# A change to a kernel

A Trainium2 kernel in raw Bass. Each change is traced through the code before it is run; then its result is given, and at the end why.

## The inputs

From the reference program:

~~~python
kernel_name = 'mk_dlrm_tower_d1_rec_r8_2b71e3'
~~~

The reference program's inputs, by name, type and shape:

~~~text
r_dense_features: float32 [2048, 128]
ids: int32 [2048, 26]
tbl_0: float32 [1000, 128]
tbl_1: float32 [1000, 128]
tbl_2: float32 [125000, 128]
tbl_3: float32 [1250, 128]
tbl_4: float32 [1000, 128]
tbl_5: float32 [12500, 128]
tbl_6: float32 [12500, 128]
tbl_7: float32 [12500, 128]
tbl_8: float32 [1000, 128]
tbl_9: float32 [1000, 128]
tbl_10: float32 [1000, 128]
tbl_11: float32 [12500, 128]
tbl_12: float32 [1000, 128]
tbl_13: float32 [1250, 128]
tbl_14: float32 [12500, 128]
tbl_15: float32 [12500, 128]
tbl_16: float32 [1000, 128]
tbl_17: float32 [1250, 128]
tbl_18: float32 [12500, 128]
tbl_19: float32 [1000, 128]
tbl_20: float32 [12500, 128]
tbl_21: float32 [1000, 128]
tbl_22: float32 [12500, 128]
tbl_23: float32 [1250, 128]
tbl_24: float32 [1000, 128]
tbl_25: float32 [1000, 128]
W_top1: float32 [607, 512]
b_top1: float32 [512]
W_top2: float32 [512, 256]
b_top2: float32 [256]
W_top3: float32 [256, 1]
~~~

## The kernel

This version passes the check below.

~~~python
import concourse.bass as bass
from concourse import mybir
from concourse.alu_op_type import AluOpType as ALU
from contextlib import ExitStack
import itertools
B, F, D = 2048, 26, 128
ROWS = [1000, 1000, 125000, 1250, 1000, 12500, 12500, 12500, 1000, 1000, 1000, 12500, 1000,
        1250, 12500, 12500, 1000, 1250, 12500, 1000, 12500, 1000, 12500, 1250, 1000, 1000]
N1, N2 = 512, 256
P = 128
NF = F + 1
SMALL = min(ROWS)
LOOKUPS = (12, 11, 11, 11)
NO = min(LOOKUPS)
ONEHOT = [f for f in range(F) if ROWS[f] == SMALL][:max(LOOKUPS)]
GATHERED = [f for f in range(F) if f not in ONEHOT]
CH = 256
TILES = CH // P
NCH = B // CH
BOTH = 2 * CH
NPAIR = NCH // 2
Q = 4
NI = NF
QS = CH // Q
PACK = 2
TILE = P // (Q // PACK)
ALONE = len(GATHERED) // 2
UNITS = 2 * ALONE + 1
UNIT = [GATHERED[2 * u:2 * u + 2] for u in range(ALONE)]
ODD = ONEHOT[NO]
RING = 6
RPP = 8
TP = SMALL // RPP
PARTS = 4
PROWS = RPP // PARTS
PLACES = 3
IDSLOTS = 6
RAWS = 8
GPU = 8
GUNITS = QS // GPU
NJ = NF - 1
PAIRS = NF * (NF - 1) // 2
DIST = NF // 2
ZC = -(-PAIRS // P)
ZR = PAIRS // ZC
ZI = ZR // DIST
LAYER2 = 4
FIRST = ("i0 s0 i1 s1 l0 c0 i2 s2 l1 c1 i3 s3 r0 l2 c2 i4 s4 r1 l3 c3 i5 s5 r2 l4 c4 s6 i6 r3 l5 c5 s7 i7 r4 "
         "l6 c6 s8 i8 r5 l7 c7 s9 i9 r6 f l8 c8 s10 i10 l9 c9 s11 i11 r8 l10 c10 r9 j0 l11 c11 e0 e1 e2 e3 r10 j1 "
         "e4 e5 g j2 e6 e7 r11 j3 j4 j5")
SECOND = ("l0 q12 l1 q13 q14 d0 d1 d2 d3 d4 d5 d6 c0 d7 c1 o0 r0 o1 o2 r1 o3 r2 o4 "
          "l2 c2 r3 i6 l3 c3 r4 i7 l4 c4 r5 i8 l5 c5 i9 l6 c6 r6 i10 l7 c7 r7 f l8 c8 r8 l9 c9 r9 l10 c10 r10 "
          "j0 m0 g m1 e0 e1 r11 e2 e3 e4 e5 e6 e7 r12 m2 j1 m3 r13 j2 j3 m4 r14 j4 j5")
LEAD = "l0 l1 r0 o0 o1 r1 d0 d1 d2 d3 d4 d5 d6 c0 d7 c1 r2 o2 r3 o3 o4 r4 "
THIRD = (LEAD + "l2 c2 l3 c3 r5 i6 l4 c4 r6 i7 l5 c5 i8 r7 f l6 c6 i9 l7 c7 r8 i10 l8 c8 r9 l9 c9 l10 c10 r10 "
         "j0 m0 g m1 r11 e0 e1 e2 e3 r12 e4 e5 e6 e7 r13 m2 j1 m3 r14 j2 j3 m4 j4 j5")
LAST = (LEAD + "l2 c2 l3 c3 r5 i6 l4 c4 r6 i7 l5 c5 i8 r7 f l6 c6 i9 l7 c7 r8 i10 l8 c8 r9 l9 c9 r10 g l10 c10 r11 "
        "m0 m1 r12 e0 e1 e2 e3 r13 e4 e5 e6 e7 r14")
TAIL = "k2 d0 d1 d2 d3 d4 d5 d6 d7 k3 k4 o0 o1 o2 o3 o4 m0 m1 m2 m3 m4"
ORDER = [FIRST, SECOND, THIRD, LAST, TAIL]
WEIGHT_DMAS = ZC + 6
DMA = 16
def steps(order):
    return [(step[0], int(step[1:] or 0)) for step in order.split()]
def looked(j):
    return sum(LOOKUPS[:j])
def unit_no(j, u):
    return UNITS * j - (j > 0) + u - (j == 0 and u > ALONE)
def pair(row):
    i, d = divmod(row, DIST)
    if i == NF - 1:
        return NJ - DIST + d, NF - 1
    i, j = divmod(i * (NJ + 1) + d + 1, NJ)
    return min(i, j), max(i, j)
assert sorted(pair(row) for row in range(PAIRS)) == [(a, b) for a in range(NF) for b in range(a + 1, NF)]
Z_DMAS = ZC + 2
def dlrm_tower(nc, dense_t, dense_f, idx, ids_t, tables, w1, b1, w2, b2, w3, y):
    fp32, fp32r, i32, i16 = mybir.dt.float32, mybir.dt.float32r, mybir.dt.int32, mybir.dt.int16
    ACT = mybir.ActivationFunctionType
    dots_dram = nc.dram_tensor("dots_scratch", (2, NI * (NJ + 1), CH), fp32, kind="Internal").ap()
    ctx = ExitStack()
    with ctx:
        def sb(name, shape, dt):
            return ctx.enter_context(nc.sbuf_tensor(name, shape, dt))
        def ps(name, shape, dt):
            return ctx.enter_context(nc.psum_tensor(name, shape, dt))
        def sem(name):
            return ctx.enter_context(nc.semaphore(name))
        feat = sb("feat", [P, 2, CH, NF], fp32)
        table_hi = sb("table_hi", [P, NO + 1, RPP * D], fp32r)
        table_lo = sb("table_lo", [P, NO + 1, RPP * D], fp32r)
        onehot = sb("onehot", [P, PLACES, PROWS, BOTH], fp32r)
        ids_bc = sb("ids_bc", [P, IDSLOTS, BOTH], i16)
        rows = sb("rows", [P, RING, 2, TILES, D], fp32)
        dense_sb = sb("dense_sb", [P, CH], fp32)
        idx_sb = sb("idx_sb", [P, 2, UNITS * 2 * TILES], i32)
        dots = sb("dots", [P, PACK * NJ * QS], fp32)
        zt = sb("zt", [P, ZC + 1, CH], fp32)
        w1_sb = sb("w1_sb", [P, ZC + 1, N1], fp32)
        w2_sb = sb("w2_sb", [P, N1 // P, N2], fp32)
        w3_sb = sb("w3_sb", [P, N2], fp32)
        b1_sb = sb("b1_sb", [P, N1 // P], fp32)
        b2_sb = sb("b2_sb", [P, N2], fp32)
        h1 = sb("h1", [P, N1 // P, CH], fp32)
        h2 = sb("h2", [P, TILES, N2], fp32)
        y_sb = sb("y_sb", [P, B // P], fp32)
        row_i = sb("row_i", [P, 1], i32)
        row_f = sb("row_f", [P, 1], fp32)
        ident = sb("ident", [P, P], fp32)
        diag = h1[:, 2, 0:P].bitcast(i32)
        w1_dense2 = h1[:, 0:2, :].rearrange("p a b -> p (a b)")
        def raw_table(u):
            slot = u % RAWS
            if slot < 3:
                return dots[:, slot * RPP * D:(slot + 1) * RPP * D]
            if slot == 3:
                return zt[:].rearrange("p c b -> p (c b)")
            if slot == 4:
                return h1[:].rearrange("p c b -> p (c b)")
            if slot == 7:
                return w2_sb[:].rearrange("p c n -> p (c n)")
            return w1_sb[:, 2 * (slot - 5):2 * (slot - 4), :].rearrange("p c n -> p (c n)")
        tr_ps = ps("tr_ps", [P, 2, 2, CH], fp32)
        oh_ps = ps("oh_ps", [P, 2, BOTH], fp32)
        dot_ps = ps("dot_ps", [P, 2, 512], fp32)
        mlp_ps = ps("mlp_ps", [P, 2, 512], fp32)
        idx_loaded = [sem(f"idx_loaded{p}") for p in range(2)]
        ids_loaded = [sem(f"ids_loaded{s}") for s in range(IDSLOTS)]
        rows_loaded = [sem(f"rows_loaded{s}") for s in range(RING)]
        dense_loaded = sem("dense_loaded")
        table_loaded = [sem(f"table_loaded{u}") for u in range(NO + 1)]
        dense_out = sem("dense_out")
        weights_loaded = sem("weights_loaded")
        iotas_made = sem("iotas_made")
        ids_shifted = sem("ids_shifted")
        row_f_made = sem("row_f_made")
        ident_made = sem("ident_made")
        hi_made = sem("hi_made")
        lo_made = sem("lo_made")
        w1_summed = sem("w1_summed")
        onehot_made = sem("onehot_made")
        onehot_read = sem("onehot_read")
        transposed = sem("transposed")
        transposed_out = sem("transposed_out")
        looked_up_out = sem("looked_up_out")
        dots_done = sem("dots_done")
        dots_out_act = sem("dots_out_act")
        dots_out_dve = sem("dots_out_dve")
        dots_stored = sem("dots_stored")
        z_loaded = [sem(f"z_loaded{p}") for p in range(2)]
        l1_done = sem("l1_done")
        h1_made = sem("h1_made")
        l2_done = sem("l2_done")
        h2_made = sem("h2_made")
        y_made = sem("y_made")
        y_stored = sem("y_stored")
        def onehot_part(m, part):
            return onehot[0:TP, (PARTS * m + part) % PLACES]
        def feat_view(par, fs):
            v = feat[:, par].rearrange("p b f -> p f b")
            return v[:, fs[0] + 1:fs[-1] + 2:max(fs[-1] - fs[0], 1)]
        def unit_view(u):
            if u == ALONE:
                return feat[:, :, :, ODD + 1]
            return feat_view(int(u > ALONE), UNIT[u % (ALONE + 1)])
        def spare(a, b):
            return feat[:, 0].rearrange("p b f -> p (b f)")[:, a:b]
        def z_of(n):
            if n >= NCH - 2:
                z = n - (NCH - 2)
                return spare(z * (ZC + 1) * CH, (z + 1) * (ZC + 1) * CH).rearrange("p (c b) -> p c b", b=CH)
            return zt[:]
        def dots_of(n):
            if n == NCH - 1:
                return spare(2 * (ZC + 1) * CH, 2 * (ZC + 1) * CH + PACK * NJ * QS)
            return dots[:]
        def dot_rows(t):
            return slice(TILE * t, TILE * t + PACK * NI)
        def dot_copy(n, v, t):
            dst = dots_of(n)[dot_rows(t)].rearrange("p (x g) -> p x g", g=QS)[:, :, v * GPU:(v + 1) * GPU]
            src = dot_ps[dot_rows(t), v % 2, 0:GPU * PACK * NJ].rearrange("p (g x) -> p x g", g=GPU)
            return dst, src
        block = ctx.enter_context(nc.Block())
        @block.sync
        def _(sp):
            def load_idx(j):
                if j >= 2:
                    sp.wait_ge(transposed, unit_no(j - 1, 0))
                sp.dma_start(idx_sb[:, j % 2, :], idx[j]).then_inc(idx_loaded[j % 2], DMA)
            def load_ids(m):
                if m >= IDSLOTS:
                    sp.wait_ge(onehot_made, PARTS * (m - IDSLOTS + 1))
                sp.dma_start(ids_bc[:, m % IDSLOTS, :], ids_t[m:m + 1, :].broadcast_to([P, BOTH])
                             ).then_inc(ids_loaded[m % IDSLOTS], DMA)
            def load_dense(n):
                if n:
                    sp.wait_ge(dense_out, n)
                sp.dma_start(dense_sb[:], dense_f[n]).then_inc(dense_loaded, DMA)
            def load_table(u):
                raw = raw_table(u)
                src = tables[ONEHOT[u]].rearrange("(r c) d -> r (c d)", c=RPP)
                if u >= RAWS:
                    sp.wait_ge(lo_made, u - RAWS + 1)
                if u == 4:
                    sp.wait_ge(ident_made, 1)
                sp.dma_start(raw[0:120], src[0:120]).then_inc(table_loaded[u], DMA)
                sp.dma_start(raw[120:TP], src[120:TP]).then_inc(table_loaded[u], DMA)
            def store_products(n):
                sp.wait_ge(dots_out_act, GUNITS * (n + 1))
                sp.wait_ge(dots_out_dve, GUNITS * (n + 1))
                products = dots_dram[n % 2, 0:NI * NJ, :].rearrange("(i j) b -> i j b", j=NJ)
                for q in range(Q):
                    row = TILE * (q // PACK) + NI * (q % PACK)
                    own = dots_of(n)[row:row + NI].rearrange("p (k j g) -> p k j g", k=PACK, j=NJ)
                    sp.dma_start(products[:, :, q * QS:(q + 1) * QS], own[:, q % PACK]).then_inc(dots_stored, DMA)
            def make_z(n):
                z = z_of(n)
                loaded = z_loaded[n % 2]
                if 0 < n < NCH - 2:
                    sp.wait_ge(l1_done, N1 // P * n)
                sp.dma_start(z[:, ZC, :], dense_t[n]).then_inc(loaded, DMA)
                sp.wait_ge(dots_stored, Q * DMA * (n + 1))
                for c in range(ZC):
                    i0, m = c * ZI, min(ZI, NF - 1 - c * ZI)
                    runs = dots_dram[n % 2, i0 * (NJ + 1) + 1:(i0 + m) * (NJ + 1) + 1, :]
                    sp.dma_start(z[0:m * DIST, c, :],
                                 runs.rearrange("(i d) b -> i d b", d=NJ + 1)[:, 0:DIST, :]
                                 ).then_inc(loaded, DMA)
                sp.dma_start(z[ZR - DIST:ZR, ZC - 1, :], dots_dram[n % 2, NI * NJ - DIST:NI * NJ, :]
                             ).then_inc(loaded, DMA)
            load_idx(0)
            for u in range(IDSLOTS):
                load_ids(u)
                load_table(u)
            for u in range(IDSLOTS, RAWS):
                load_table(u)
            load_dense(0)
            load_idx(1)
            for u in range(RAWS, NO + 1):
                load_table(u)
                load_ids(u - RAWS + IDSLOTS)
            for u in range(NO + 1 - RAWS + IDSLOTS, NO + 1):
                load_ids(u)
            load_dense(1)
            for u in range(3):
                load_ids(looked(1) + u)
            sp.wait_ge(lo_made, RAWS)
            for c in range(ZC):
                sp.dma_start(w1_sb[0:ZR, c, :], w1[D + c * ZR:D + (c + 1) * ZR, :]).then_inc(weights_loaded, DMA)
            sp.dma_start(w1_sb[:, ZC, :], w1[0:D, :]).then_inc(weights_loaded, DMA)
            sp.dma_start(w1_dense2, w1[D + PAIRS:, :]).then_inc(weights_loaded, DMA)
            sp.dma_start(w2_sb[:], w2.rearrange("(c p) n -> p c n", p=P)).then_inc(weights_loaded, DMA)
            sp.dma_start(w3_sb[:], w3.broadcast_to([P, N2])).then_inc(weights_loaded, DMA)
            sp.dma_start(b1_sb[:], b1).then_inc(weights_loaded, DMA)
            sp.dma_start(b2_sb[:], b2.broadcast_to([P, N2])).then_inc(weights_loaded, DMA)
            for j in range(NPAIR):
                n = 2 * j
                if j:
                    store_products(n - 1)
                    for u in range(IDSLOTS, NO - 2):
                        load_ids(looked(j) + u)
                    make_z(n - 1)
                    for u in range(NO - 2, NO):
                        load_ids(looked(j) + u)
                    load_dense(n + 1)
                if j < NPAIR - 1:
                    for u in range(0 if j else 3, IDSLOTS):
                        load_ids(looked(j + 1) + u)
                store_products(n)
                make_z(n)
                if j < NPAIR - 1:
                    load_dense(n + 2)
                if j < NPAIR - 2:
                    load_idx(j + 2)
            store_products(NCH - 1)
            make_z(NCH - 1)
            sp.wait_ge(y_made, TILES * NCH)
            sp.dma_start(y, y_sb[:]).then_inc(y_stored, DMA)
            sp.wait_ge(y_stored, DMA)
        @block.gpsimd
        def _(pool):
            nc.gpsimd.iota(row_i[:], [[1, 1]], base=0, channel_multiplier=-RPP)
            nc.gpsimd.iota(diag, [[1, P]], base=0, channel_multiplier=-1).then_inc(iotas_made, 1)
            for j, u in itertools.product(range(NPAIR), range(UNITS)):
                if j == 0 and u == ALONE:
                    continue
                i = unit_no(j, u)
                if u == 0:
                    pool.wait_ge(idx_loaded[j % 2], DMA * (j // 2 + 1))
                if i >= RING:
                    pool.wait_ge(transposed, i - RING + 1)
                for k in range(2):
                    f = ODD if u == ALONE else UNIT[u % (ALONE + 1)][k]
                    for t in range(TILES):
                        x = (2 * u + k) * TILES + t
                        nc.gpsimd.indirect_dma_start(
                            rows[:, i % RING, k, t, :], None, tables[f],
                            bass.IndirectOffsetOnAxis(ap=idx_sb[:, j % 2, x:x + 1], axis=0),
                        ).then_inc(rows_loaded[i % RING], DMA)
        @block.scalar
        def _(act):
            def split_hi(u):
                act.wait_ge(table_loaded[u], 2 * DMA)
                nc.scalar.activation(table_hi[0:TP, u, :], raw_table(u)[0:TP], ACT.Copy).then_inc(hi_made, 1)
            def shift_ids(m):
                act.wait_ge(ids_loaded[m % IDSLOTS], DMA * (m // IDSLOTS + 1))
                ids = ids_bc[:, m % IDSLOTS, :]
                nc.scalar.activation(ids, ids, ACT.Identity, bias=row_f[:, 0:1]).then_inc(ids_shifted, 1)
            def dense_to_feat(n):
                act.wait_ge(dense_loaded, DMA * (n + 1))
                nc.scalar.activation(feat_view(n % 2, [-1])[:, 0], dense_sb[:], ACT.Copy).then_inc(dense_out, 1)
            def transposed_to_feat(j, u):
                i = unit_no(j, u)
                act.wait_ge(transposed, i + 1)
                nc.scalar.activation(unit_view(u), tr_ps[:, i % 2], ACT.Copy).then_inc(transposed_out, 1)
            def looked_up_to_feat(j, u):
                m = looked(j) + u
                act.wait_ge(onehot_read, PARTS * (m + 1))
                if j:
                    act.wait_ge(dots_done, 2 * j * GUNITS)
                both = feat[:, :, :, ONEHOT[u] + 1]
                nc.scalar.activation(both, oh_ps[:, m % 2, :].rearrange("p (c b) -> p c b", c=2), ACT.Copy
                                     ).then_inc(looked_up_out, 1)
            def dots_to_sbuf(n, v):
                act.wait_ge(dots_done, n * GUNITS + v + 1)
                if v == 0 and 0 < n < NCH - 1:
                    act.wait_ge(dots_stored, Q * DMA * n)
                nc.scalar.activation(*dot_copy(n, v, 0), ACT.Copy).then_inc(dots_out_act, 1)
            def relu1(n, x):
                if n == 0 and x == 0:
                    act.wait_ge(weights_loaded, WEIGHT_DMAS * DMA)
                    act.wait_ge(w1_summed, 1)
                act.wait_ge(l1_done, n * (N1 // P) + x + 1)
                nc.scalar.activation(h1[:, x, :], mlp_ps[:, x % 2, 0:CH], ACT.Relu,
                                     bias=b1_sb[:, x:x + 1]).then_inc(h1_made, 1)
            act.wait_ge(iotas_made, 1)
            nc.scalar.activation(row_f[:], row_i[:], ACT.Copy).then_inc(row_f_made, 1)
            act.wait_ge(row_f_made, 1)
            for j in range(NPAIR + 1):
                n = 2 * j
                for kind, x in steps(ORDER[j]):
                    if kind == "i":
                        shift_ids(looked(j) + x)
                    if kind == "j":
                        shift_ids(looked(j + 1) + x)
                    if kind == "s":
                        split_hi(x)
                    if kind == "c":
                        looked_up_to_feat(j, x)
                    if kind == "r":
                        transposed_to_feat(j, x)
                    if kind == "q":
                        transposed_to_feat(j - 1, x)
                    if kind == "f":
                        dense_to_feat(n)
                    if kind == "g":
                        dense_to_feat(n + 1)
                    if kind == "d":
                        dots_to_sbuf(n - 1, x)
                    if kind == "e":
                        dots_to_sbuf(n, x)
                    if kind in "kom" and x < LAYER2:
                        relu1(n - 3 + "kom".index(kind), x)
        @block.vector
        def _(dve):
            dve.wait_ge(iotas_made, 1)
            nc.vector.tensor_scalar(ident[:], diag, 0.0, None, ALU.is_equal).then_inc(ident_made, 1)
            def split_lo(u):
                dve.wait_ge(hi_made, u + 1)
                nc.vector.tensor_tensor(table_lo[0:TP, u, :], raw_table(u)[0:TP],
                                        table_hi[0:TP, u, :].bitcast(fp32), ALU.subtract).then_inc(lo_made, 1)
            def make_part(m, part):
                if part == 0:
                    dve.wait_ge(ids_shifted, m + 1)
                if PARTS * m + part >= PLACES:
                    dve.wait_ge(onehot_read, PARTS * m + part + 1 - PLACES)
                for c in range(PROWS):
                    last = nc.vector.tensor_scalar(onehot_part(m, part)[:, c, :], ids_bc[0:TP, m % IDSLOTS, :],
                                                   float(part * PROWS + c), None, ALU.is_equal)
                last.then_inc(onehot_made, 1)
            def dots_to_sbuf(n):
                for v in range(GUNITS):
                    dve.wait_ge(dots_done, n * GUNITS + v + 1)
                    if v == 0 and 0 < n < NCH - 1:
                        dve.wait_ge(dots_stored, Q * DMA * n)
                    nc.vector.tensor_copy(*dot_copy(n, v, 1)).then_inc(dots_out_dve, 1)
            def layer3(n):
                if n:
                    dve.wait_ge(y_made, n * TILES)
                for t in range(TILES):
                    dve.wait_ge(l2_done, n * TILES + t + 1)
                    nc.vector.tensor_tensor(h2[:, t, :], mlp_ps[:, t, 0:N2], b2_sb[:], ALU.add).then_inc(h2_made, 1)
                for t in range(TILES):
                    dve.wait_ge(h2_made, n * TILES + t + 1)
                    nc.vector.scalar_tensor_tensor(h2[:, t, :], h2[:, t, :], 0.0, w3_sb[:], ALU.max, ALU.mult,
                                                   accum_out=y_sb[:, n * TILES + t:n * TILES + t + 1]
                                                   ).then_inc(y_made, 1)
            for u in range(NO + 1):
                split_lo(u)
                for part in range(PARTS):
                    make_part(u, part)
            dve.wait_ge(weights_loaded, WEIGHT_DMAS * DMA)
            nc.vector.tensor_tensor(w1_sb[:, ZC, :], w1_sb[:, ZC, :], w1_dense2, ALU.add).then_inc(w1_summed, 1)
            for j in range(NPAIR):
                n = 2 * j
                if j:
                    for i in range(PLACES, 2 * PARTS + PLACES):
                        make_part(looked(j) + i // PARTS, i % PARTS)
                    dots_to_sbuf(n - 1)
                    layer3(n - 2)
                    for i in range(2 * PARTS + PLACES, NO * PARTS):
                        make_part(looked(j) + i // PARTS, i % PARTS)
                if j < NPAIR - 1:
                    for i in range(PLACES):
                        make_part(looked(j + 1) + i // PARTS, i % PARTS)
                dots_to_sbuf(n)
                if 0 < j < NPAIR - 1:
                    layer3(n - 1)
            dots_to_sbuf(NCH - 1)
            for n in range(NCH - 3, NCH):
                layer3(n)
        @block.tensor
        def _(pe):
            def transposes(j, u):
                i = unit_no(j, u)
                pe.wait_ge(rows_loaded[i % RING], DMA * TILES * 2 * (i // RING + 1))
                if i == 0:
                    pe.wait_ge(ident_made, 1)
                if i >= 2:
                    pe.wait_ge(transposed_out, i - 1)
                for k in range(2):
                    for t in range(TILES):
                        last = nc.tensor.transpose(tr_ps[:, i % 2, k, t * P:(t + 1) * P], rows[:, i % RING, k, t, :],
                                                   ident[:])
                last.then_inc(transposed, 1)
            def lookup(j, u):
                m = looked(j) + u
                if j == 0:
                    pe.wait_ge(hi_made, u + 1)
                    pe.wait_ge(lo_made, u + 1)
                if m >= 2:
                    pe.wait_ge(looked_up_out, m - 1)
                for part in range(PARTS):
                    pe.wait_ge(onehot_made, PARTS * m + part + 1)
                    for table in (table_hi, table_lo):
                        for c in range(PROWS):
                            row = part * PROWS + c
                            last = nc.tensor.matmul(oh_ps[:, m % 2, :], table[0:TP, u, row * D:(row + 1) * D],
                                                    onehot_part(m, part)[:, c, :],
                                                    start=(table is table_hi and row == 0),
                                                    stop=(table is table_lo and row == RPP - 1))
                    last.then_inc(onehot_read, 1)
            def dot_products(n, v):
                if v == 0:
                    pe.wait_ge(transposed_out, unit_no(n // 2, UNITS if n % 2 else ALONE + (n > 0)))
                    pe.wait_ge(looked_up_out, looked(n // 2 + 1))
                    pe.wait_ge(dense_out, n + 1)
                if n or v >= 2:
                    pe.wait_ge(dots_out_act, n * GUNITS + v - 1)
                    pe.wait_ge(dots_out_dve, n * GUNITS + v - 1)
                for gi in range(GPU):
                    for t in range(Q // PACK):
                        b0 = Q * (v * GPU + gi) + PACK * t
                        batches = feat[:, n % 2, b0:b0 + PACK, :]
                        last = nc.tensor.matmul(dot_ps[dot_rows(t), v % 2, gi * PACK * NJ:(gi + 1) * PACK * NJ],
                                                batches.rearrange("p q f -> p (q f)"),
                                                batches[:, :, 0:NJ],
                                                start=True, stop=True)
                last.then_inc(dots_done, 1)
            def layer1(n, x):
                if x == 0:
                    pe.wait_ge(z_loaded[n % 2], DMA * Z_DMAS * (n // 2 + 1))
                    if n == 0:
                        pe.wait_ge(weights_loaded, WEIGHT_DMAS * DMA)
                        pe.wait_ge(w1_summed, 1)
                if x < 2 and n:
                    pe.wait_ge(h2_made, n * TILES - 1 + x)
                if x >= 2:
                    pe.wait_ge(h1_made, n * (N1 // P) + x - 1)
                for c in range(ZC + 1):
                    m = ZR if c < ZC else P
                    last = nc.tensor.matmul(mlp_ps[:, x % 2, 0:CH], w1_sb[0:m, c, x * P:(x + 1) * P],
                                            z_of(n)[0:m, c, :], start=(c == 0), stop=(c == ZC))
                last.then_inc(l1_done, 1)
            def layer2(n):
                for t in range(TILES):
                    for c in range(N1 // P):
                        if t == 0 and c in (0, N1 // P - 1):
                            pe.wait_ge(h1_made, (N1 // P) * (n + 1) - (c == 0))
                        last = nc.tensor.matmul(mlp_ps[:, t, 0:N2], h1[:, c, t * P:(t + 1) * P],
                                                w2_sb[:, c, :], start=(c == 0), stop=(c == N1 // P - 1))
                    last.then_inc(l2_done, 1)
            for j in range(NPAIR + 1):
                n = 2 * j
                for kind, x in steps(ORDER[j]):
                    if kind == "l":
                        lookup(j, x)
                    if kind == "r":
                        transposes(j, x)
                    if kind == "q":
                        transposes(j - 1, x)
                    if kind == "d":
                        dot_products(n - 1, x)
                    if kind == "e":
                        dot_products(n, x)
                    if kind in "kom" and x < LAYER2:
                        layer1(n - 3 + "kom".index(kind), x)
                    if kind in "kom" and x == LAYER2:
                        layer2(n - 3 + "kom".index(kind))
def kernel(**inputs):
    import numpy as np
    import concourse.bacc as bacc
    from concourse.bass_utils import run_bass_kernel_spmd
    nc = bacc.Bacc("TRN2", target_bir_lowering=False, num_devices=1, dynamic_dma_scratch_size=4096)
    ids = np.ascontiguousarray(inputs["ids"])
    dense = np.asarray(inputs["r_dense_features"])
    ids16 = ids.view(np.int16).reshape(B, F, -1)[:, :, 0]
    def grouped(a):
        return a.reshape(Q, QS, -1).transpose(1, 0, 2).reshape(CH, -1)
    def rows_of(n, fs):
        return grouped(ids[n * CH:(n + 1) * CH, fs]).reshape(TILES, P, -1).transpose(1, 2, 0).reshape(P, -1)
    idx = np.stack([np.concatenate([rows_of(n, GATHERED), rows_of(n, [ODD]), rows_of(n + 1, [ODD]),
                                    rows_of(n + 1, GATHERED)], 1) for n in range(0, NCH, 2)])
    looked_up = np.concatenate([np.concatenate([grouped(ids16[n * CH:(n + 1) * CH, ONEHOT[:LOOKUPS[n // 2]]]).T
                                                for n in (2 * j, 2 * j + 1)], 1) for j in range(NPAIR)])
    place = {ab: row for row, ab in enumerate((a, b) for a in range(NF) for b in range(a + 1, NF))}
    order = np.r_[0:D, [D + place[pair(row)] for row in range(PAIRS)], D + PAIRS:2 * D + PAIRS]
    arrays = {
        "dense_t": dense.reshape(NCH, CH, D).transpose(0, 2, 1),
        "dense_f": np.stack([grouped(dense[n * CH:(n + 1) * CH]).T for n in range(NCH)]),
        "idx": idx,
        "ids_t": looked_up,
    }
    for f in range(F):
        arrays[f"tbl_{f}"] = inputs[f"tbl_{f}"]
    arrays["W_top1"], arrays["W_top2"] = np.asarray(inputs["W_top1"])[order], inputs["W_top2"]
    arrays["b_top1"] = np.asarray(inputs["b_top1"]).reshape(-1, P).T
    for name in ("b_top2", "W_top3"):
        arrays[name] = np.asarray(inputs[name]).reshape(1, N2)
    arrays = {name: np.ascontiguousarray(a) for name, a in arrays.items()}
    aps = {name: nc.dram_tensor(name + "_dram", a.shape, mybir.dt.from_np(a.dtype), kind="ExternalInput").ap()
           for name, a in arrays.items()}
    y = nc.dram_tensor("y_dram", (P, B // P), mybir.dt.float32, kind="ExternalOutput").ap()
    dlrm_tower(nc, aps["dense_t"], aps["dense_f"], aps["idx"], aps["ids_t"], [aps[f"tbl_{f}"] for f in range(F)],
               aps["W_top1"], aps["b_top1"], aps["W_top2"], aps["b_top2"], aps["W_top3"], y)
    r = run_bass_kernel_spmd(nc, [{name + "_dram": a for name, a in arrays.items()}], core_ids=[0])
    return r.results[0]["y_dram"].T.reshape(B, 1)
~~~

## The check

Each version is built for the chip and then run in the instruction-level simulator with its race detector on. The run must end, and the outputs must be finite and agree with the reference within bounds. A version can fail by a data race, a semaphore race, a deadlock, NaN or inf, wrong values, a read of memory that it has not written, or a refusal by the build. The simulator fills memory that was never written with NaN and refuses most reads of bytes that still belong to an earlier tile.

## Change 1, to the kernel above

~~~diff
--- before.py
+++ after.py
@@ -129,6 +129,7 @@
         rows_loaded = [sem(f"rows_loaded{s}") for s in range(RING)]
         dense_loaded = sem("dense_loaded")
         table_loaded = [sem(f"table_loaded{u}") for u in range(NO + 1)]
+        weights_x = sem("weights_x")
         dense_out = sem("dense_out")
         weights_loaded = sem("weights_loaded")
         iotas_made = sem("iotas_made")
@@ -365,6 +366,8 @@
         def _(dve):
             dve.wait_ge(iotas_made, 1)
             nc.vector.tensor_scalar(ident[:], diag, 0.0, None, ALU.is_equal).then_inc(ident_made, 1)
+            dve.wait_ge(rows_loaded[0], 64)
+            nc.vector.transpose(h1[32:64, 0:1].rearrange("p (f a) b -> p f a b", f=1, a=1)[:, :, :, 0:64].rearrange("p f a (x b) -> p (f a) x b", x=2), rows[64:96, 0, :, 0:1, 32:64]).then_inc(weights_x, 1)
             def split_lo(u):
                 dve.wait_ge(hi_made, u + 1)
                 nc.vector.tensor_tensor(table_lo[0:TP, u, :], raw_table(u)[0:TP],
~~~

### Trace

1. The diff, hunk by hunk.
   - Hunk 1 adds one semaphore, `weights_x`.
   - Hunk 2 adds, on the vector queue after the `ident` write, `dve.wait_ge(rows_loaded[0], 64)` and one `nc.vector.transpose`. It reads `rows[64:96, 0, :, 0:1, 32:64]`, writes `h1[32:64, 0:1]` columns 0:64 and increments `weights_x`.

2. Shapes. `rows` is [P, RING, 2, TILES, D]; index 0 drops RING, so the source is [32, 2, 1, 32] fp32. `h1[32:64, 0:1]` is [32, 1, 256]; the rearrange gives p f a b = [32, 1, 1, 256], then 0:64, then "p f a (x b) -> p (f a) x b" with x=2 gives [32, 1, 2, 32]. Source free dims are (2, 1, 32) and destination (1, 2, 32): 64 elements each, two 32×32 blocks. The dims are ordered differently, yet in flat order both walk two blocks of 32. The source starts at partition 64 and the destination at 32, both quadrant starts. The only SBUF tensor input is one operand, so the two-input quadrant rule does not apply. Whether the builder demands equal shapes for a transpose is not settled by a printed line.

3. The wait value. Unit i=0 issues 2 × TILES = 4 indirect DMAs, each +16 on `rows_loaded[0]`, so 64 is the full count. Can i=6 add to the same semaphore before the wait is met? Unit 6 needs `pool.wait_ge(transposed, 1)`, which follows PE's `pe.wait_ge(rows_loaded[0], 64)`. Increments past 64 thus come after 64 is reached; the wait at 64 can only be met by unit 0's four DMAs. The semaphore race closes there.

4. Deadlock. Pool needs `idx_loaded[0]` ≥ 16, from the first sync DMA, which waits on nothing. Its four gathers do not wait on vector. Vector therefore proceeds, and `ident_made` was incremented before the wait. No cycle.

5. Read of `rows` slot 0 against its next writer. Unit 6's gather writes `rows[:, 0, ...]` after `transposed` ≥ 1. That semaphore is incremented by PE's transposes of unit 0, which wait on `rows_loaded[0]` and `ident_made`; `ident_made` precedes the new instruction. Does PE need anything vector makes later? FIRST on PE reaches "r0" only after "l0" and "l1". `lookup(0, 0)` waits `lo_made` ≥ 1 and `onehot_made`, both from vector instructions issued after the new transpose. `split_lo(0)` is on the same queue, and a wait on its increment implies the earlier vector instruction completed, if vector completes in order; the queue is strict FIFO. So unit 6's gather follows the new read.

6. Writes to `h1`. The transpose covers partitions 32..63, `h1[:, 0, 0:64]`, bytes 0..255 of the row. Who else uses these? `raw_table(4)` is all of `h1` (4 × 256 fp32 = 4 KiB), filled by `load_table(4)`: `raw[0:120]` covers partitions 32..63. Its only guard is `if u == 4: sp.wait_ge(ident_made, 1)`, which protects `diag`, `h1[:, 2, 0:P]`.

7. Does anything order the table DMA with the new write? `ident_made` is incremented by the `tensor_scalar` ahead of the new instruction, so it says nothing about the transpose. Sync's other waits before `load_table(4)`: `load_ids(u)` for u < IDSLOTS has none, `load_idx(0)` has none, tables 0 to 3 have none. Thus the DMA of table 4 may start when `ident` is done, while vector stands at `rows_loaded[0]` for four gathers. In the other direction, the transpose waits on gathers only, not on `table_loaded[4]`. The two writes to the same bytes are unordered.

8. Could a later event order it indirectly? `split_hi(4)` reads `h1` after `table_loaded[4]` ≥ 32 on the scalar queue, with no wait on `weights_x`. Its read follows steps s0..s3, which wait for `table_loaded` alone, so the transpose may also race with that read. `split_lo(4)` is behind it in vector order, but that does not order the DMA. Nothing waits on `weights_x` anywhere in the code.

9. Consequence if not caught as a race: table 4 rows held by partitions 32..63 could be overwritten, giving wrong lookups, or the DMA could land last and hide the write. Later uses, `w1_dense2` and relu outputs, come after `lo_made` ≥ RAWS and are clear.

10. Weighing. Shape legality is the remaining doubt; the operands match in element count, dtype and block size. The semaphore count and the `rows` read close. The unordered write-write on `h1` between the vector transpose and the table 4 DMA exists on every schedule, and wrong values depend on timing. The forecast is a data race on `h1`.

Verdict before the run: it fails with a data race (chance of passing: 4 in 100).

### Result

The version failed with a data race.

~~~text
RaceCondition: Single-core race (core 0)
WRITE(h1) without proper synchronization with prior op WRITE(h1) that updates table_loaded4 to 16, but this WRITE only waited on table_loaded4 >= 0. The prior op is SDMA packets on HWDGE queue of SP (qSPDynamicHW) engines 0,1,2,3,4,5,6,7,8,9,10,11,12,13,14 (#14 on engine 0).
Prior Instruction I-67 :  SP DMACopy wait:S[ident_made]>=1 out=[dt.float32@h1_set:[[1024, 120], [1, 1024]]] in=[dt.float32@tbl_9_dram_set:[[1024, 120], [1, 1024]]] queue=qSPDynamicHW mode=Copy oob_is_err=True cce_op=AluOpType.bypass single_packet=False ant_dge_precooked=True  update:S[table_loaded4]+=16
Current Instruction I-1650 : DVE StreamTranspose wait:S[rows_loaded0]>=64 out=[dt.float32@h1_set+32768:[[1024, 32], [1, 64]]] in=[dt.float32@rows_set+196640:[[3072, 32], [256, 2], [1, 32]]]  update:S[weights_x]++1
~~~

## Trying a fix

Step 7 found it: prior I-67, the table 4 DMA, waited only for `ident_made` >= 1, and current I-1650, the transpose, waited for no `table_loaded4`. The DMA must also wait for `weights_x`, since `split_lo(4)` needs the table data intact, written last.

~~~diff
--- before.py
+++ after.py
@@ -205,4 +205,5 @@
                 if u == 4:
                     sp.wait_ge(ident_made, 1)
+                    sp.wait_ge(weights_x, 1)
                 sp.dma_start(raw[0:120], src[0:120]).then_inc(table_loaded[u], DMA)
                 sp.dma_start(raw[120:TP], src[120:TP]).then_inc(table_loaded[u], DMA)
~~~

The wait puts both table 4 DMAs after the transpose, so `h1` holds the table before `split_hi(4)` reads it. No cycle arises: the transpose needs four gathers, which need only `idx_loaded[0]`, and sync issues that load first. `weights_x` has one increment, matching the count of 1. Unit 6 overwrites `rows` slot 0 only after PE has passed `lo_made`. The remaining risk is the transpose's differing operand shapes, which the race may have hidden. Chance of passing: 90 in 100.

The patched version passed the check.

The run confirms that the new wait removes the race and brings no deadlock; the patched version was not run on a chip. The patch cures the fault: one order for the two writes is required, and table 4 is written last. It gives up the overlap of unit 0's gathers with table 4 and the sync loads queued behind it. The transpose's result is then overwritten unread, and no line of the change reads it.

## Why change 1 failed

Two writes to the same bytes from different queues need a semaphore wait, or a chain of waits, that puts one wholly before the other; the message reports that none stands between these two. Before the change, `ident_made` was guard enough, because only the read of `diag` had to precede the table DMA into `h1`.

A chip can be harmed (not run). The Trainium skill's architecture overview calls unsynced concurrent access to the same memory a real hazard. If the DMA lands first, the transpose overwrites part of table 4 before `split_hi(4)` reads it.

The trace in hindsight. The forecast was right. Steps 6 and 7 decided it.

Step 8 is false where it says the read "follows steps s0..s3, which wait for `table_loaded` alone, so the transpose may also race with that read". In FIRST, `c0` stands before `s4` on the scalar queue. `c0` waits for `onehot_read` at 4, and PE's lookup behind it waits for `lo_made` at 1, made by `split_lo(0)`, which vector issues after the transpose. The read of table 4 is therefore ordered after the transpose, and this second fault does not exist.

The doubt over operand shapes is settled: the failing version was built and its transpose reached the race detector, and the patched version passed with that instruction unchanged.

To carry over. When an added instruction writes a buffer that also serves as a staging area under another name, as `h1` does through `raw_table`, check that the guard of the staging DMA covers the new instruction, or that the new instruction waits for that DMA and for the last reads of what it staged. A semaphore incremented by an earlier instruction on the same queue says nothing about the added one.
